# A change to a kernel

A Trainium2 kernel in Tile. Each change is traced through the code before it is run; then its result is given, and at the end why.

## The reference

~~~python
import numpy as np
import jax
import jax.numpy as jnp
def _softmax(x, axis=-1):
    return jax.nn.softmax(x, axis=axis)
def _gelu(x):
    return jax.nn.gelu(x, approximate=True)
def _silu(x):
    return jax.nn.silu(x)
def _sigmoid(x):
    return jax.nn.sigmoid(x)
def _layernorm(x, axis=-1, eps=1e-05):
    m = jnp.mean(x, axis=axis, keepdims=True)
    v = jnp.var(x, axis=axis, keepdims=True)
    return (x - m) / jnp.sqrt(v + eps)
def _scatter_add(tgt, idx, src, axis=0):
    return tgt.at[idx].add(src)
def _segment_sum(src, seg, n):
    return jax.ops.segment_sum(src, seg, n)
kernel_name = 'mk_adaln_d1_jaxref_r8_7e6d00'
def setup_inputs(seed: int=0):
    np.random.seed(seed)
    _w = jnp.asarray
    def _L0_attn_setup():
        import jax, jax.numpy as jnp
        import numpy as np
        B, S, D = (8, 256, 128)
        EPS = 1e-07
        def _loc_weights(steps):
            idx = jnp.arange(steps)
            location = jnp.abs(idx[None, :] - idx[:, None]).astype(jnp.float32)
            lw = 1.0 / (location + EPS) * (location != 0).astype(jnp.float32)
            return lw
        key = jax.random.key(seed)
        kx, kw = jax.random.split(key)
        x = jax.random.normal(kx, (B, S, D), dtype=jnp.float32)
        limit = float(np.sqrt(6.0 / (D + D)))
        W = jax.random.uniform(kw, (D, D), dtype=jnp.float32, minval=-limit, maxval=limit)
        b = jnp.zeros((D,), dtype=jnp.float32)
        return {'x': x, 'W': W, 'b': b}
    _L0_attn_in = _L0_attn_setup()
    def _L0_ffn_setup():
        import jax, jax.numpy as jnp
        import numpy as np
        D_MODEL, D_FF, N_EXPERTS, TOP_K = (128, 512, 8, 2)
        BATCH, SEQ = (2, 256)
        key = jax.random.key(seed)
        ks = jax.random.split(key, 10)
        s = 0.02
        return {'x': jax.random.normal(ks[0], (BATCH, SEQ, D_MODEL), jnp.float32), 'Wg': jax.random.normal(ks[1], (D_MODEL, N_EXPERTS), jnp.float32) * s, 'W1': jax.random.normal(ks[2], (N_EXPERTS, D_MODEL, D_FF), jnp.float32) * s, 'b1': jnp.zeros((N_EXPERTS, D_FF), jnp.float32), 'W2': jax.random.normal(ks[3], (N_EXPERTS, D_FF, D_MODEL), jnp.float32) * s, 'b2': jnp.zeros((N_EXPERTS, D_MODEL), jnp.float32), 'Ws1': jax.random.normal(ks[4], (D_MODEL, D_FF), jnp.float32) * s, 'bs1': jnp.zeros((D_FF,), jnp.float32), 'Ws2': jax.random.normal(ks[5], (D_FF, D_MODEL), jnp.float32) * s, 'bs2': jnp.zeros((D_MODEL,), jnp.float32)}
    _L0_ffn_in = _L0_ffn_setup()
    _L0_c = _w((lambda *s: np.random.randn(*s).astype(np.float32) * 0.05)(8, 128))
    _L0_wmod = _w((lambda *s: np.random.randn(*s).astype(np.float32) * 0.05)(128, 6 * 128) * 128 ** (-0.5))
    _d = {'L0_attn_x': _L0_attn_in['x'], 'L0_attn_W': _L0_attn_in['W'], 'L0_attn_b': _L0_attn_in['b'], 'L0_ffn_Wg': _L0_ffn_in['Wg'], 'L0_ffn_W1': _L0_ffn_in['W1'], 'L0_ffn_b1': _L0_ffn_in['b1'], 'L0_ffn_W2': _L0_ffn_in['W2'], 'L0_ffn_b2': _L0_ffn_in['b2'], 'L0_ffn_Ws1': _L0_ffn_in['Ws1'], 'L0_ffn_bs1': _L0_ffn_in['bs1'], 'L0_ffn_Ws2': _L0_ffn_in['Ws2'], 'L0_ffn_bs2': _L0_ffn_in['bs2'], 'L0_c': _L0_c, 'L0_wmod': _L0_wmod}
    _x0 = _d['L0_attn_x']
    _d['L0_attn_x'] = jax.random.normal(jax.random.fold_in(jax.random.key(seed), 1), (8, 1024, 128), dtype=_x0.dtype)
    del _x0
    return _d
def reference(L0_attn_x, L0_attn_W, L0_attn_b, L0_ffn_Wg, L0_ffn_W1, L0_ffn_b1, L0_ffn_W2, L0_ffn_b2, L0_ffn_Ws1, L0_ffn_bs1, L0_ffn_Ws2, L0_ffn_bs2, L0_c, L0_wmod):
    def _L0_attn_ref(x, W, b):
        import jax, jax.numpy as jnp
        import numpy as np
        B, S, D = (8, 256, 128)
        EPS = 1e-07
        def _loc_weights(steps):
            idx = jnp.arange(steps)
            location = jnp.abs(idx[None, :] - idx[:, None]).astype(jnp.float32)
            lw = 1.0 / (location + EPS) * (location != 0).astype(jnp.float32)
            return lw
        steps = x.shape[1]
        x_tran = jnp.matmul(x, W) + b
        weights = jnp.einsum('bsd,btd->bst', x_tran, x)
        lw = _loc_weights(steps)
        weights = jnp.exp(jnp.tanh(weights * lw))
        off_diag = 1.0 - jnp.eye(steps, dtype=weights.dtype)
        weights = weights * off_diag
        weights = weights / (jnp.sum(weights, axis=-1, keepdims=True) + EPS)
        return jnp.matmul(weights, x)
    def _L0_ffn_ref(x, Wg, W1, b1, W2, b2, Ws1, bs1, Ws2, bs2):
        import jax, jax.numpy as jnp
        import numpy as np
        D_MODEL, D_FF, N_EXPERTS, TOP_K = (128, 512, 8, 2)
        BATCH, SEQ = (2, 256)
        B, S, D = x.shape
        xf = x.reshape(B * S, D)
        T = B * S
        logits = xf @ Wg
        top_vals, top_idx = jax.lax.top_k(logits, TOP_K)
        top_w = jax.nn.softmax(top_vals, axis=-1)
        combine = jnp.zeros((T, N_EXPERTS), x.dtype).at[jnp.arange(T)[:, None], top_idx].add(top_w)
        h = jax.nn.relu(jnp.einsum('td,edf->tef', xf, W1) + b1)
        sparse = jnp.einsum('te,tef,efd->td', combine, h, W2)
        sparse = sparse + combine @ b2
        shared = jax.nn.relu(xf @ Ws1 + bs1) @ Ws2 + bs2
        out = sparse + shared
        return out.reshape(B, S, D)
    x = L0_attn_x
    mod = (_silu(L0_c) @ L0_wmod).reshape(L0_c.shape[0], 6, 1, -1)
    sa, ca, ga, sb, cb, gb = (mod[:, 0], mod[:, 1], mod[:, 2], mod[:, 3], mod[:, 4], mod[:, 5])
    ga = (2 * (ga >= 0) - 1) * jnp.maximum(jnp.abs(ga), 0.25)
    gb = (2 * (gb >= 0) - 1) * jnp.maximum(jnp.abs(gb), 0.25)
    h = _layernorm(x, axis=-1) * (1 + ca) + sa
    x = x + ga * _L0_attn_ref(h, L0_attn_W, L0_attn_b)
    h = _layernorm(x, axis=-1) * (1 + cb) + sb
    x = x + gb * _L0_ffn_ref(h, L0_ffn_Wg, L0_ffn_W1, L0_ffn_b1, L0_ffn_W2, L0_ffn_b2, L0_ffn_Ws1, L0_ffn_bs1, L0_ffn_Ws2, L0_ffn_bs2)
    return x
_drawn_inputs = setup_inputs
def setup_inputs(seed=0):
    import zlib
    import numpy as np
    out = dict(_drawn_inputs(seed))
    spreads = {'L0_attn_b': (0.0, 0.8),
     'L0_ffn_b1': (0.0, 0.8),
     'L0_ffn_b2': (0.0, 0.462),
     'L0_ffn_bs1': (0.0, 0.8),
     'L0_ffn_bs2': (0.0, 0.336)}
    factors = {'L0_attn_W': 8.0,
     'L0_ffn_Wg': 2.872,
     'L0_ffn_W1': 5.207,
     'L0_ffn_W2': 4.073,
     'L0_ffn_Ws1': 3.706,
     'L0_ffn_Ws2': 2.849}
    for name, (base, spread) in spreads.items():
        noise = np.random.default_rng([zlib.crc32(name.encode()), seed]).standard_normal(out[name].shape)
        drawn = base * np.exp(spread * noise) if base else spread * noise
        out[name] = jnp.asarray(drawn.astype(out[name].dtype))
    for name, factor in factors.items():
        out[name] = (out[name] * factor).astype(out[name].dtype)
    return out
~~~

## The kernel

This version passes the check below.

~~~python
from contextlib import ExitStack
import concourse.bass as bass
import concourse.tile as tile
from concourse import mybir
from concourse.masks import make_identity
from concourse._compat import with_exitstack
F32 = mybir.dt.float32
F32R = mybir.dt.float32r
BF16 = mybir.dt.bfloat16
I32 = mybir.dt.int32
AF = mybir.ActivationFunctionType
ALU = mybir.AluOpType
AX = mybir.AxisListType
PSUM = bass.MemoryType.PSUM
DRAM = bass.MemoryType.DRAM
LN_EPS = 1e-5
ATT_EPS = 1e-7
FLOOR = 0.25
LOWEST = -3.0e38
MAGIC = 0x5F3759DF
NOWHERE = 1 << 20
@with_exitstack
def kernel_body(
    ctx: ExitStack,
    tc: tile.TileContext,
    x: bass.AP,
    W: bass.AP,
    b_attn: bass.AP,
    Wg: bass.AP,
    W1: bass.AP,
    b1: bass.AP,
    W2: bass.AP,
    b2: bass.AP,
    Ws1: bass.AP,
    bs1: bass.AP,
    Ws2: bass.AP,
    bs2: bass.AP,
    c: bass.AP,
    wmod: bass.AP,
    out: bass.AP,
):
    nc = tc.nc
    B, S, D = x.shape
    E, _, DFF = W1.shape
    P = 128
    K = 2
    assert D == P
    NB = S // P
    H = 512
    NH = S // H
    HB = H // P
    FC = DFF // P
    G = 256
    GB = G // P
    NTOK = B * S
    CAP = NTOK + G
    NT = (NTOK * K + E * (G - 1)) // G
    R = D + 2
    NROW = E * CAP + G
    O_B1, O_W2 = 2 * DFF, 2 * DFF + FC
    O_B2 = O_W2 + FC * D
    WR = O_B2 + D
    PE, POOL = mybir.EngineType.PE, mybir.EngineType.Pool
    const = ctx.enter_context(tc.tile_pool(name="const", bufs=1))
    p1 = ctx.enter_context(tc.tile_pool(name="p1", bufs=1))
    p2 = ctx.enter_context(tc.tile_pool(name="p2", bufs=2))
    p3 = ctx.enter_context(tc.tile_pool(name="p3", bufs=3))
    p4 = ctx.enter_context(tc.tile_pool(name="p4", bufs=4))
    p8 = ctx.enter_context(tc.tile_pool(name="p8", bufs=8))
    small = ctx.enter_context(tc.tile_pool(name="small", bufs=2))
    dram = ctx.enter_context(tc.tile_pool(name="dram", bufs=1, space=DRAM))
    ps_mm = ctx.enter_context(tc.tile_pool(name="ps_mm", bufs=3, space=PSUM))
    ps_av = ctx.enter_context(tc.tile_pool(name="ps_av", bufs=3, space=PSUM))
    ps_tp = ctx.enter_context(tc.tile_pool(name="ps_tp", bufs=2, space=PSUM))
    def bank_mm(name: str):
        return ps_mm.tile([P, H], F32, tag="mm", name=name)
    def bank_av(name: str):
        return ps_av.tile([P, H], F32, tag="av", name=name)
    def bank_tp(name: str):
        return ps_tp.tile([P, H], F32, tag="tp", name=name)
    rows_d = dram.tile([NROW, R], F32, name="rows_d")
    res_d = dram.tile([NTOK * K, D], F32, name="res_d")
    wblk_d = dram.tile([E * P, WR], F32, name="wblk_d")
    mod_d = dram.tile([B, 6 * D], F32, name="mod_d")
    lw1_d = dram.tile([2 * S], F32, name="lw1_d")
    lwx_d = dram.tile([P * 2 * S], F32, name="lwx_d")
    wblk_v = wblk_d.rearrange("(e p) c -> e p c", p=P)
    NV = E * FC + FC + 1 + B
    R_BS1, R_BA, R_C = E * FC, E * FC + FC, E * FC + FC + 1
    vrows = const.tile([NV, P], F32, name="vrows")
    nc.scalar.dma_start(vrows[R_C:NV, :], c)
    nc.scalar.dma_start(vrows[0:R_BS1, :], b1.rearrange("e (f p) -> (e f) p", p=P))
    nc.scalar.dma_start(vrows[R_BS1:R_BA, :], bs1.rearrange("(f p) -> f p", p=P))
    nc.scalar.dma_start(vrows[R_BA:R_C, :], b_attn.rearrange("(o p) -> o p", o=1))
    x1s = [const.tile([P, NB, D], F32, name=f"x1_{b}") for b in range(B)]
    def load_x(b: int):
        nc.sync.dma_start(x1s[b], x[b].rearrange("(n p) d -> p n d", p=P))
    load_x(0)
    wmod_sb = p4.tile([P, 6 * D], F32, tag="wt", name="wmod_sb")
    nc.sync.dma_start(wmod_sb, wmod)
    W_sb = p4.tile([P, D], F32, tag="sh", name="W_sb")
    nc.scalar.dma_start(W_sb, W)
    ident = const.tile([P, P], F32, name="ident")
    make_identity(nc, ident)
    offdiag = const.tile([P, P], F32, name="offdiag")
    nc.gpsimd.memset(offdiag, 1.0)
    nc.gpsimd.affine_select(
        out=offdiag,
        in_=offdiag,
        compare_op=ALU.not_equal,
        fill=0.0,
        base=0,
        pattern=[[-1, P]],
        channel_multiplier=1,
    )
    LOFF = S - P
    LN = LOFF + S
    LW = 2 * S
    LC = LW // P
    off_i = p4.tile([P, LC], I32, tag="sh", name="off_i")
    nc.gpsimd.iota(off_i, pattern=[[1, LC]], base=-S, channel_multiplier=LC)
    off = p4.tile([P, LC], F32, tag="sh", name="off")
    lw1 = p4.tile([P, LC], F32, tag="sh", name="lw1")
    nc.vector.tensor_copy(off, off_i)
    nc.vector.scalar_tensor_tensor(off, off, -1.0, off, op0=ALU.mult, op1=ALU.max)
    nc.vector.tensor_scalar_add(lw1, off, ATT_EPS)
    nc.vector.reciprocal(lw1, lw1)
    nc.vector.scalar_tensor_tensor(lw1, off, 0.0, lw1, op0=ALU.not_equal, op1=ALU.mult)
    nc.scalar.dma_start(lw1_d.rearrange("(p c) -> p c", c=LC), lw1)
    nc.scalar.dma_start(
        lwx_d.rearrange("(p w) -> p w", w=LW), lw1_d.partition_broadcast(P)
    )
    lw = const.tile([P, LN], F32, name="lw")
    nc.scalar.dma_start(
        lw,
        lwx_d[P : P + P * (LW - 1)].rearrange("(p w) -> p w", w=LW - 1)[:, 0:LN],
    )
    pcol = bank_tp("pcol")
    nc.tensor.transpose(pcol[:, :NV], vrows, ident[:NV, :NV])
    cols = const.tile([P, NV], F32, name="cols")
    nc.vector.tensor_copy(cols, pcol[:, :NV])
    siluT = const.tile([P, B], F32, name="siluT")
    nc.scalar.activation(siluT, cols[:, R_C:NV], AF.Exp, scale=-1.0)
    nc.vector.tensor_scalar_add(siluT, siluT, 1.0)
    nc.vector.reciprocal(siluT, siluT)
    nc.vector.tensor_mul(siluT, siluT, cols[:, R_C:NV])
    def floored(g, sgn):
        nc.vector.tensor_scalar(sgn, g, 0.0, 2.0, op0=ALU.is_ge, op1=ALU.mult)
        nc.vector.tensor_scalar_add(sgn, sgn, -1.0)
        nc.vector.scalar_tensor_tensor(g, g, -1.0, g, op0=ALU.mult, op1=ALU.max)
        nc.vector.scalar_tensor_tensor(g, g, FLOOR, sgn, op0=ALU.max, op1=ALU.mult)
    sbc = p4.tile([P, P], F32, tag="sh", name="sbc")
    nc.vector.tensor_copy(sbc, siluT[:, 0:1].to_broadcast([P, P]))
    pm0 = bank_tp("pm0")[:, : 2 * D]
    nc.tensor.matmul(pm0, sbc, wmod_sb[:, 0 : 2 * D], start=True, stop=True)
    mod0 = p4.tile([P, 2, D], F32, tag="sh", name="mod0")
    nc.vector.tensor_copy(mod0[:, 0, :], pm0[:, 0:D])
    nc.vector.tensor_scalar_add(mod0[:, 1, :], pm0[:, D : 2 * D], 1.0)
    mrow = p3.tile([B, 6, D], F32, tag="hid", name="mrow")
    for j in range(2):
        pm = bank_tp(f"pm_{j}")
        nc.tensor.matmul(
            pm[:B, : 3 * D],
            siluT,
            wmod_sb[:, 3 * j * D : 3 * (j + 1) * D],
            start=True,
            stop=True,
        )
        nc.vector.tensor_copy(
            mrow[:, 3 * j : 3 * (j + 1), :].rearrange("b j d -> b (j d)"),
            pm[:B, : 3 * D],
        )
    msgn = p4.tile([B, D], F32, tag="sh", name="msgn")
    for j in (1, 4):
        nc.vector.tensor_scalar_add(mrow[:, j, :], mrow[:, j, :], 1.0)
    for j in (2, 5):
        floored(mrow[:, j, :], msgn)
    nc.sync.dma_start(mod_d, mrow.rearrange("b j d -> b (j d)"))
    mods = {}
    def load_mod(b: int):
        t = p2.tile([P, 5, D], F32, tag="mod", name=f"mod_{b}")
        nc.sync.dma_start(
            t.rearrange("p j d -> p (j d)"), mod_d[b, 0 : 5 * D].partition_broadcast(P)
        )
        mods[b] = t
    load_mod(0)
    gb = const.tile([P, B, D], F32, name="gb")
    nc.sync.dma_start(gb, mod_d[:, 5 * D : 6 * D].partition_broadcast(P))
    def split(hi, lo, src):
        nc.scalar.copy(hi, src)
        nc.vector.tensor_sub(lo, src, hi.bitcast(F32))
    W_hi = const.tile([P, D], F32R, name="W_hi")
    W_lo = const.tile([P, D], F32R, name="W_lo")
    split(W_hi, W_lo, W_sb)
    def normalize(dst, src, kind: str, name: str):
        st = small.tile([P, NB, nc.vector.BN_STATS_DIM], F32, tag=f"st{kind}", name=f"st_{name}")
        mv = small.tile([P, NB, nc.vector.BN_AGGR_DIM], F32, tag=f"mv{kind}", name=f"mv_{name}")
        for i in range(NB):
            nc.vector.bn_stats(st[:, i, :], src[:, i, :])
            nc.vector.bn_aggr(mv[:, i, :], st[:, i, :])
        v = small.tile([P, NB], F32, tag=f"v{kind}", name=f"v_{name}")
        nc.vector.tensor_scalar_add(v, mv[:, :, 1], LN_EPS)
        y = small.tile([P, NB], F32, tag=f"y{kind}", name=f"y_{name}")
        a = small.tile([P, NB], F32, tag=f"a{kind}", name=f"a_{name}")
        yi, vi = y.bitcast(I32), v.bitcast(I32)
        nc.vector.tensor_scalar(yi, vi, 1, None, op0=ALU.arith_shift_right)
        nc.vector.tensor_scalar(yi, yi, -1, MAGIC, op0=ALU.mult, op1=ALU.add)
        for _ in range(3):
            nc.vector.tensor_mul(a, y, y)
            nc.vector.scalar_tensor_tensor(a, a, -0.5, v, op0=ALU.mult, op1=ALU.mult)
            nc.vector.scalar_tensor_tensor(y, a, 1.5, y, op0=ALU.add, op1=ALU.mult)
        nc.vector.scalar_tensor_tensor(
            a, mv[:, :, 0], -1.0, y, op0=ALU.mult, op1=ALU.mult
        )
        for i in range(NB):
            nc.scalar.activation(
                dst[:, i, :],
                src[:, i, :],
                AF.Identity,
                bias=a[:, i : i + 1],
                scale=y[:, i : i + 1],
            )
    def transposed(hi, lo, src, name: str):
        n = hi.shape[-1] // P
        for g in range(0, n, HB):
            m = min(HB, n - g)
            pt = bank_tp(f"pt_{name}_{g}")
            for i in range(m):
                nc.tensor.transpose(pt[:, i * P : (i + 1) * P], src(g + i), ident)
            part = slice(g * P, (g + m) * P)
            split(hi[:, part], lo[:, part], pt[:, : m * P])
    def product3(acc, a_hi, a_lo, b_hi, b_lo):
        nc.tensor.matmul(acc, a_hi, b_hi, start=True, stop=False)
        nc.tensor.matmul(acc, a_hi, b_lo, start=False, stop=False)
        nc.tensor.matmul(acc, a_lo, b_hi, start=False, stop=True)
    hs, hTs, qTs, pavs, wts, openers = {}, {}, {}, {}, {}, {}
    QB = 3
    def norm1(b: int):
        mod = mods[b] if b else mod0
        eng = nc.gpsimd if b else nc.vector
        h = p2.tile([P, NB, D + 1], F32, tag="h", name=f"h_{b}")
        hd = h[:, :, 0:D]
        nc.gpsimd.memset(h[:, :, D : D + 1], 1.0)
        normalize(hd, x1s[b], "a", f"a{b}")
        eng.tensor_mul(hd, hd, mod[:, 1:2, :].to_broadcast([P, NB, D]))
        eng.tensor_add(hd, hd, mod[:, 0:1, :].to_broadcast([P, NB, D]))
        hs[b] = h
    def turn_h(b: int):
        h = hs[b]
        hT = p1.tile([P, 2, S], F32R, tag="hT", name=f"hT_{b}")
        transposed(hT[:, 0, :], hT[:, 1, :], lambda i: h[:, i, 0:D], f"h{b}")
        hTs[b] = hT
    def queries(b: int):
        hT = hTs[b]
        qT = p1.tile([P, 2, S], F32R, tag="qT", name=f"qT_{b}")
        for g in range(NH):
            q = slice(g * H, (g + 1) * H)
            pq = bank_mm(f"pq_{b}_{g}")
            product3(pq, W_hi, W_lo, hT[:, 0, q], hT[:, 1, q])
            ba = cols[:, R_BA : R_BA + 1]
            nc.scalar.activation(qT[:, 0, q], pq, AF.Identity, bias=ba)
            nc.vector.scalar_tensor_tensor(
                qT[:, 1, q],
                pq,
                ba,
                qT[:, 0, q].bitcast(F32),
                op0=ALU.add,
                op1=ALU.subtract,
            )
        qTs[b] = qT
    def scores(b: int, n: int):
        hT, qT = hTs[b], qTs[b]
        wt = p4.tile([P, S], F32, tag="wt", name=f"wt_{b}_{n}")
        keys = slice(n * P, (n + 1) * P)
        for g in range(NH):
            q = slice(g * H, (g + 1) * H)
            psc = bank_mm(f"psc_{b}_{n}_{g}")
            product3(psc, hT[:, 0, keys], hT[:, 1, keys], qT[:, 0, q], qT[:, 1, q])
            l0 = g * H - n * P + LOFF
            nc.vector.tensor_mul(wt[:, q], psc, lw[:, l0 : l0 + H])
        nc.scalar.activation(wt, wt, AF.Tanh)
        nc.scalar.activation(wt, wt, AF.Exp)
        nc.vector.tensor_mul(wt[:, keys], wt[:, keys], offdiag)
        wts[b, n] = wt
    def attend(b: int, n: int):
        h, wt = hs[b], wts.pop((b, n))
        if n == 0:
            pavs[b] = [bank_av(f"pav_{b}_{i}") for i in range(0, NB, QB)]
        for i in range(NB):
            o = (i % QB) * (D + 1)
            opens = n == 0 and i % QB == 0
            with ExitStack() as after:
                if n == 0 and not opens:
                    after.enter_context(tc.issue_after(openers[b, i // QB]))
                mm = nc.tensor.matmul(
                    pavs[b][i // QB][:, o : o + D + 1],
                    wt[:, i * P : (i + 1) * P],
                    h[:, n, :],
                    start=opens,
                    stop=(n == NB - 1 and i in (QB - 1, 2 * QB - 1, NB - 1)),
                )
            if opens:
                openers[b, i // QB] = mm.ins
    def attended(b: int):
        mod, x1 = mods[b], x1s[b]
        for j, pa in enumerate(pavs.pop(b)):
            m = min(QB, NB - j * QB)
            pv = pa[:, : m * (D + 1)].rearrange("p (i d) -> p i d", d=D + 1)
            den = small.tile([P, QB], F32, tag="den", name=f"den_{b}_{j}")
            nc.vector.tensor_scalar_add(den[:, :m], pv[:, :, D], ATT_EPS)
            nc.vector.reciprocal(den[:, :m], den[:, :m])
            av = p4.tile([P, QB, D], F32, tag="sh", name=f"av_{b}_{j}")
            for i in range(m):
                nc.vector.scalar_tensor_tensor(
                    av[:, i, :],
                    pv[:, i, 0:D],
                    den[:, i : i + 1],
                    mod[:, 2, :],
                    op0=ALU.mult,
                    op1=ALU.mult,
                )
            xp = x1[:, j * QB : j * QB + m, :]
            nc.vector.tensor_add(xp, xp, av[:, :m, :])
    Wgx = const.tile([P, 2, E], F32R, name="Wgx")
    ws1 = const.tile([P, 2, DFF], F32R, name="ws1")
    ws2 = const.tile([P, FC, D], F32, name="ws2")
    rank = const.tile([P, NB, E], F32, name="rank")
    ecap = const.tile([P, NB, E], F32, name="ecap")
    before = const.tile([P, P], BF16, name="before")
    ones = const.tile([P, P], BF16, name="ones")
    cum = const.tile([P, 2, NB + 1, E], BF16, name="cum")
    bs2x = const.tile([2, G], F32R, name="bs2x")
    ones2 = const.tile([2, P], F32R, name="ones2")
    pad = const.tile([P, GB, R], F32, name="pad")
    first = const.tile([P, E], F32, name="first")
    wrow = const.tile([P, E], F32, name="wrow")
    upto = const.tile([P, E, E], F32, name="upto")
    t_f = const.tile([P, 1], F32, name="t_f")
    def row_group(ins):
        tc.add_to_no_dep_group("rows", ins)
    def row_writer(ins):
        tc.declare_no_dep(ins, group="rows", reason="each writes rows of its own")
        row_group(ins)
    def iota_f32(dst, pattern, base, mult, name: str):
        t = p4.tile(list(dst.shape), I32, tag="sh", name=name)
        nc.gpsimd.iota(t, pattern=pattern, base=base, channel_multiplier=mult)
        nc.vector.tensor_copy(dst, t)
    def routing_constants():
        Wg_sb = p4.tile([P, E], F32, tag="sh", name="Wg_sb")
        nc.sync.dma_start(Wg_sb, Wg)
        split(Wgx[:, 0, :], Wgx[:, 1, :], Wg_sb)
        iota_f32(rank, [[0, NB], [-1, E]], E, 0, "rank_i")
        iota_f32(ecap, [[0, NB], [CAP, E]], 0, 0, "ecap_i")
        iota_f32(first, [[CAP, E]], -E * CAP, G, "first_i")
        iota_f32(wrow, [[P, E]], 0, 0, "wrow_i")
        iota_f32(t_f, [[0, 1]], 0, 1, "t_i")
        nc.gpsimd.memset(upto, 1.0)
        nc.gpsimd.affine_select(
            out=upto,
            in_=upto,
            compare_op=ALU.is_ge,
            fill=0.0,
            base=0,
            pattern=[[1, E], [-1, E]],
            channel_multiplier=0,
        )
        nc.gpsimd.memset(ones, 1.0)
        nc.gpsimd.affine_select(
            out=before,
            in_=ones,
            compare_op=ALU.is_gt,
            fill=0.0,
            base=0,
            pattern=[[1, P]],
            channel_multiplier=-1,
        )
        nc.gpsimd.memset(cum, 0.0)
        nc.gpsimd.memset(pad, 0.0)
        nc.gpsimd.memset(pad.bitcast(I32)[:, :, D : D + 1], NOWHERE)
        w = nc.sync.dma_start(
            rows_d[E * CAP : NROW, :].rearrange("(p n) d -> p n d", n=GB), pad
        )
        row_writer(w.ins)
    def mixture_constants():
        w1f = p4.tile([P, DFF], F32, tag="sh", name="ws1_f")
        nc.sync.dma_start(w1f, Ws1)
        split(ws1[:, 0, :], ws1[:, 1, :], w1f)
        nc.sync.dma_start(ws2, Ws2.rearrange("(f p) d -> p f d", p=P))
        nc.gpsimd.memset(ones2.bitcast(F32), 1.0)
        bf = p4.tile([1, G], F32, tag="sh", name="bs2_f")
        for i in range(GB):
            nc.sync.dma_start(
                bf[:, i * D : (i + 1) * D], bs2.rearrange("(o d) -> o d", o=1)
            )
        blo = p4.tile([1, G], F32R, tag="sh", name="bs2_lo")
        split(bs2x[0:1, :], blo, bf)
        nc.sync.dma_start(bs2x[1:2, :].bitcast(F32), blo.bitcast(F32))
        nc.sync.dma_start(
            wblk_v[:, :, O_B1:O_W2].rearrange("e p f -> p e f"),
            cols[:, 0:R_BS1].rearrange("p (e f) -> p e f", f=FC),
        )
        for e in range(E):
            nc.sync.dma_start(
                wblk_v[e, :, O_W2:O_B2].rearrange("p (f d) -> p f d", d=D),
                W2[e].rearrange("(f p) d -> p f d", p=P),
            )
            nc.sync.dma_start(wblk_v[e, :, O_B2:WR], b2[e].partition_broadcast(P))
            f = p4.tile([P, DFF], F32, tag="sh", name=f"w1f_{e}")
            nc.sync.dma_start(f, W1[e])
            s = p3.tile([P, 2, DFF], F32R, tag="hid", name=f"w1s_{e}")
            split(s[:, 0, :], s[:, 1, :], f)
            nc.sync.dma_start(
                wblk_v[e, :, 0:O_B1], s.rearrange("p j f -> p (j f)").bitcast(F32)
            )
    def first_of_largest(v, name: str):
        m = small.tile([P, NB], F32, tag=f"m{name[0]}", name=f"m_{name}")
        nc.vector.tensor_reduce(m, v, AX.X, ALU.max)
        oh = small.tile([P, NB, E], F32, tag=f"oh{name[0]}", name=f"oh_{name}")
        nc.vector.tensor_tensor(
            oh, v, m.unsqueeze(2).to_broadcast([P, NB, E]), ALU.is_equal
        )
        nc.vector.tensor_mul(oh, oh, rank)
        r = small.tile([P, NB], F32, tag="r", name=f"r_{name}")
        nc.vector.tensor_reduce(r, oh, AX.X, ALU.max)
        nc.vector.tensor_tensor(
            oh, oh, r.unsqueeze(2).to_broadcast([P, NB, E]), ALU.is_equal
        )
        return m, oh
    h2Ts, sts, lgTs, picks, plis = {}, {}, {}, {}, {}
    def norm2(b: int):
        mod = mods[b]
        st = p2.tile([P, NB, K, R], F32, tag="stage", name=f"stage_{b}")
        hd = st[:, :, 0, 0:D]
        normalize(hd, x1s[b], "f", f"f{b}")
        nc.vector.tensor_mul(hd, hd, mod[:, 4:5, :].to_broadcast([P, NB, D]))
        nc.vector.tensor_add(hd, hd, mod[:, 3:4, :].to_broadcast([P, NB, D]))
        nc.scalar.copy(st[:, :, 1, 0:D], hd)
        nc.gpsimd.iota(
            st.bitcast(I32)[:, :, :, D],
            pattern=[[K * P, NB], [1, K]],
            base=b * S * K,
            channel_multiplier=K,
        )
        sts[b] = st
    def turn_m(b: int):
        st = sts[b]
        h2T = p3.tile([P, 2, S], F32R, tag="big", name=f"h2T_{b}")
        transposed(h2T[:, 0, :], h2T[:, 1, :], lambda i: st[:, i, 0, 0:D], f"m{b}")
        h2Ts[b] = h2T
    def logits(b: int):
        h2T = h2Ts[b]
        lgTs[b] = []
        for g in range(NH):
            q = slice(g * H, (g + 1) * H)
            pgT = bank_tp(f"pgT_{b}_{g}")[: 2 * E, :]
            for j in range(2):
                nc.tensor.matmul(
                    pgT,
                    Wgx.rearrange("p j e -> p (j e)"),
                    h2T[:, j, q],
                    start=(j == 0),
                    stop=(j == 1),
                )
            lg = p4.tile([2 * E, H], F32, tag="sh", name=f"lgT_{b}_{g}")
            nc.scalar.copy(lg, pgT)
            lgTs[b].append(lg)
    def pick(b: int):
        lgT = lgTs.pop(b)
        plg = bank_tp(f"plg_{b}")[:, : NB * 2 * E].rearrange("p (n e) -> p n e", e=2 * E)
        for i in range(NB):
            nc.tensor.transpose(
                plg[:, i, :],
                lgT[i // HB][:, (i % HB) * P : (i % HB + 1) * P],
                ident[: 2 * E, : 2 * E],
            )
        lg = small.tile([P, NB, E], F32, tag="lg", name=f"lg_{b}")
        nc.scalar.copy(lg, plg[:, :, E : 2 * E])
        nc.vector.tensor_add(lg, plg[:, :, 0:E], lg)
        m1, oh1 = first_of_largest(lg, f"1_{b}")
        nc.vector.scalar_tensor_tensor(lg, oh1, LOWEST, lg, op0=ALU.mult, op1=ALU.add)
        m2, oh2 = first_of_largest(lg, f"2_{b}")
        ohs = small.tile([P, NB, E], BF16, tag="ohs", name=f"ohs_{b}")
        nc.vector.tensor_add(ohs, oh1, oh2)
        cm, nx = cum[:, b % 2], cum[:, (b + 1) % 2]
        for i in range(NB):
            nc.vector.tensor_add(cm[:, i + 1, :], cm[:, i, :], ohs[:, i, :])
        nc.vector.tensor_copy(nx[:, 0, :], cm[:, NB, :])
        st = sts[b]
        w1, w2 = st[:, :, 0, D + 1], st[:, :, 1, D + 1]
        nc.vector.tensor_sub(m2, m2, m1)
        nc.scalar.activation(m2, m2, AF.Exp)
        nc.vector.tensor_scalar_add(m1, m2, 1.0)
        nc.vector.reciprocal(w1, m1)
        nc.vector.tensor_mul(w2, m2, w1)
        picks[b] = oh1, oh2, ohs
    def place(b: int):
        oh1, oh2, ohs = picks.pop(b)
        cm = cum[:, b % 2]
        ppl = bank_tp(f"ppl_{b}")[:, : NB * E]
        nc.tensor.matmul(
            ppl, before, ohs.rearrange("p n e -> p (n e)"), start=True, stop=False
        )
        nc.tensor.matmul(
            ppl, ones, cm[:, 0:NB, :].rearrange("p n e -> p (n e)"), start=False, stop=True
        )
        pl = small.tile([P, NB, E], F32, tag="pl", name=f"pl_{b}")
        nc.vector.tensor_add(pl, ppl.rearrange("p (n e) -> p n e", e=E), ecap)
        plf = small.tile([P, NB, K], F32, tag="plf", name=f"plf_{b}")
        pk = small.tile([P, NB, E], F32, tag="pk", name=f"pk_{b}")
        for k, oh in enumerate((oh1, oh2)):
            nc.vector.tensor_mul(pk, pl, oh)
            nc.vector.tensor_reduce(plf[:, :, k], pk, AX.X, ALU.add)
        pli = small.tile([P, NB, K], I32, tag="pli", name=f"pli_{b}")
        nc.vector.tensor_copy(pli, plf)
        plis[b] = pli
    def scatter(b: int, blocks):
        st, pli = sts[b], plis[b]
        for i in blocks:
            for k in range(K):
                s = nc.gpsimd.indirect_dma_start(
                    out=rows_d,
                    out_offset=bass.IndirectOffsetOnAxis(ap=pli[:, i, k : k + 1], axis=0),
                    in_=st[:, i, k, :],
                    in_offset=None,
                    bounds_check=NROW - 1,
                    oob_is_err=False,
                )
                row_writer(s.ins)
    def full_tiles(b: int):
        return max(0, -((E * (G - 1) - K * S * (b + 1)) // G))
    tabs, started = {}, {}
    tile_stage = []
    def table(b: int, n: int):
        last = b == B - 1
        assert n <= P
        pn = bank_tp(f"pn_{b}")[:, :E]
        nc.tensor.matmul(pn, ones, cum[:, (b + 1) % 2, 0, :], start=True, stop=True)
        def vec(tag: str, dt=F32, w: int = E):
            return small.tile([P, w], dt, tag=f"t_{tag}", name=f"t_{tag}_{b}")
        cnt = vec("cnt")
        nc.vector.tensor_copy(cnt, pn)
        if last:
            ends = vec("ends", I32)
            nc.vector.tensor_add(ends, cnt, ecap[:, 0, :])
            for e in range(E):
                r = nc.sync.value_load(
                    ends[0:1, e : e + 1], min_val=e * CAP, max_val=e * CAP + NTOK
                )
                w = nc.sync.dma_start(
                    rows_d[bass.ds(r, G), :].rearrange("(p n) d -> p n d", n=GB), pad
                )
                row_writer(w.ins)
        ni = vec("ni", I32)
        nc.vector.tensor_scalar_add(ni, cnt, float(G - 1 if last else 0))
        nc.vector.tensor_scalar(
            ni, ni, G.bit_length() - 1, None, op0=ALU.arith_shift_right
        )
        left = vec("left")
        nc.vector.tensor_copy(left, ni)
        done = started.get("done")
        if done is not None:
            nc.vector.tensor_sub(left, left, done)
        ee = small.tile([P, E, E], F32, tag="t_ee", name=f"t_ee_{b}")
        nc.vector.tensor_mul(ee, upto, left.unsqueeze(1).to_broadcast([P, E, E]))
        end = vec("end")
        nc.vector.tensor_reduce(end, ee, AX.X, ALU.add)
        beg = vec("beg")
        nc.vector.tensor_sub(beg, end, left)
        here, past = vec("here"), vec("past")
        nc.vector.tensor_scalar(here, beg, t_f, None, op0=ALU.is_le)
        nc.vector.tensor_scalar(past, end, t_f, None, op0=ALU.is_le)
        nc.vector.tensor_sub(here, here, past)
        row = vec("row")
        if done is None:
            nc.vector.tensor_scalar_mul(row, beg, -1.0)
        else:
            nc.vector.tensor_sub(row, done, beg)
        nc.vector.scalar_tensor_tensor(
            row, row, float(G), first, op0=ALU.mult, op1=ALU.add
        )
        nc.vector.tensor_mul(row, row, here)
        sel = vec("sel", F32, 2)
        nc.vector.tensor_reduce(sel[:, 0:1], row, AX.X, ALU.add)
        nc.vector.tensor_scalar_add(sel[:, 0:1], sel[:, 0:1], float(E * CAP))
        nc.vector.tensor_mul(here, here, wrow)
        nc.vector.tensor_reduce(sel[:, 1:2], here, AX.X, ALU.add)
        tt = vec("tt", I32, 2)
        nc.vector.tensor_copy(tt, sel)
        if not last:
            new = vec("new")
            nc.vector.tensor_scalar(new, beg, -1.0, float(n), op0=ALU.mult, op1=ALU.add)
            nc.vector.scalar_tensor_tensor(
                new, new, 0.0, left, op0=ALU.max, op1=ALU.min
            )
            if done is not None:
                nc.vector.tensor_add(new, new, done)
            started["done"] = new
        for i in range(n):
            tabs[len(tile_stage)] = tt, i
            tile_stage.append(b)
    xrs, wbs, rhTs, hids = {}, {}, {}, {}
    XR = [(p8, "xr")] * 8
    WB = [(p3, "wb")] * 3
    XR_END = XR + [(p2, "h")] * 2
    WB_END = WB + [(p1, "hT"), (p1, "qT"), (p2, "stage"), (p2, "stage")]
    def fetch_rows(t: int):
        tt, i = tabs[t]
        r = nc.sync.value_load(tt[i : i + 1, 0:1], min_val=0, max_val=E * CAP)
        bufs = XR_END if tile_stage[t] == B - 1 else XR
        pool, tag = bufs[t % len(bufs)]
        xr = pool.tile([P, GB, R], F32, tag=tag, name=f"xr_{t}")
        w = nc.sync.dma_start(
            xr, rows_d[bass.ds(r, G), :].rearrange("(p n) d -> p n d", n=GB)
        )
        row_group(w.ins)
        xrs[t] = xr
    def fetch_weights(t: int):
        tt, i = tabs[t]
        r = nc.sync.value_load(tt[i : i + 1, 1:2], min_val=0, max_val=(E - 1) * P)
        bufs = WB_END if tile_stage[t] == B - 1 else WB
        pool, tag = bufs[t % len(bufs)]
        wb = pool.tile([P, WR], F32R, tag=tag, name=f"wb_{t}")
        nc.sync.dma_start(wb.bitcast(F32), wblk_d[bass.ds(r, P), :])
        wbs[t] = wb
    def turn(t: int):
        hT = p4.tile([P, 2, G], F32R, tag="rhT", name=f"rhT_{t}")
        xr = xrs[t]
        transposed(hT[:, 0, :], hT[:, 1, :], lambda i: xr[:, i, 0:D], f"r{t}")
        rhTs[t] = hT
    def up(name: str, w, hT_hi, hT_lo, bias):
        hid = p3.tile([P, FC, G], F32, tag="hid", name=f"hid_{name}")
        for f in range(0, FC, 2):
            pu = bank_mm(f"pu_{name}_{f}").rearrange("p (k g) -> p k g", k=2)
            for k in range(2):
                fs = slice((f + k) * P, (f + k + 1) * P)
                product3(pu[:, k, :], w[:, 0, fs], w[:, 1, fs], hT_hi, hT_lo)
            for k in range(2):
                nc.scalar.activation(
                    hid[:, f + k, :], pu[:, k, :], AF.Relu, bias=bias(f + k)
                )
        return hid
    def down(acc, hid, w, opened: bool):
        for i in range(GB):
            o = slice(i * P, (i + 1) * P)
            for f in range(FC):
                nc.tensor.matmul(
                    acc[:, o],
                    hid[:, f, o],
                    w[:, f, :],
                    start=(f == 0 and not opened),
                    stop=(f == FC - 1 and (i == GB - 1 or not opened)),
                )
    def up_routed(t: int):
        hT, wb = rhTs.pop(t), wbs[t]
        hids[t] = up(
            f"r{t}",
            wb[:, 0:O_B1].rearrange("p (j f) -> p j f", j=2),
            hT[:, 0, :],
            hT[:, 1, :],
            lambda f: wb.bitcast(F32)[:, O_B1 + f : O_B1 + f + 1],
        )
    def down_routed(t: int):
        xr, hid, wf = xrs.pop(t), hids.pop(t), wbs.pop(t).bitcast(F32)
        pd = bank_tp(f"pd_r{t}")[:, :G]
        down(pd, hid, wf[:, O_W2:O_B2].rearrange("p (f d) -> p f d", d=D), False)
        y = p3.tile([P, GB, D], F32, tag="ry", name=f"ry_{t}")
        nc.vector.tensor_add(
            y,
            pd.rearrange("p (i d) -> p i d", d=D),
            wf[:, O_B2:WR].unsqueeze(1).to_broadcast([P, GB, D]),
        )
        nc.vector.tensor_mul(
            y, y, xr[:, :, D + 1 : D + 2].to_broadcast([P, GB, D])
        )
        for i in range(GB):
            s = nc.gpsimd.indirect_dma_start(
                out=res_d,
                out_offset=bass.IndirectOffsetOnAxis(
                    ap=xr.bitcast(I32)[:, i, D : D + 1], axis=0
                ),
                in_=y[:, i, :],
                in_offset=None,
                bounds_check=NTOK * K - 1,
                oob_is_err=False,
            )
            tc.declare_no_dep(s.ins, group="res", reason="each writes rows of its own")
            tc.add_to_no_dep_group("res", s.ins)
    def up_shared(b: int, r: int):
        h2T = h2Ts[b]
        q = slice(r * G, (r + 1) * G)
        hids[b, r] = up(
            f"s{b}_{r}",
            ws1,
            h2T[:, 0, q],
            h2T[:, 1, q],
            lambda f: cols[:, R_BS1 + f : R_BS1 + f + 1],
        )
    def down_shared(b: int, r: int):
        pd = bank_tp(f"pd_s{b}_{r}")[:, :G]
        nc.tensor.matmul(pd, ones2, bs2x, start=True, stop=False)
        down(pd, hids.pop((b, r)), ws2, True)
        t = p3.tile([P, GB, D], F32, tag="ry", name=f"sh_{b}_{r}")
        nc.vector.tensor_mul(
            t,
            pd.rearrange("p (i d) -> p i d", d=D),
            gb[:, b : b + 1, :].to_broadcast([P, GB, D]),
        )
        xp = x1s[b][:, r * GB : (r + 1) * GB, :]
        nc.gpsimd.tensor_add(xp, xp, t)
    units = []
    at = {"unit": 0, "rows": 0, "weights": 0, "turn": 0, "down": 0}
    def share(b: int):
        units.extend((b, r) for r in range(S // G))
    def tiles(n: int):
        k = sum(1 for u in units if isinstance(u, int))
        units.extend(range(k, k + n))
    def ahead(what: str, upto: int, do, ready):
        while at[what] < min(upto, len(units)):
            u = units[at[what]]
            if isinstance(u, int):
                if not ready(u):
                    break
                do(u)
            at[what] += 1
    def fetch():
        i = at["unit"]
        ahead("rows", i + 5, fetch_rows, lambda t: t in tabs)
        ahead("weights", i + 4, fetch_weights, lambda t: t in tabs)
    def fill(n: int):
        for _ in range(n):
            i = at["unit"]
            fetch()
            ahead("turn", i + 3, turn, lambda t: t in xrs)
            if i < len(units):
                u = units[i]
                up_routed(u) if isinstance(u, int) else up_shared(*u)
                at["unit"] += 1
            if at["down"] < i:
                u = units[at["down"]]
                down_routed(u) if isinstance(u, int) else down_shared(*u)
                at["down"] += 1
    def combine(b: int):
        x1 = x1s[b]
        y = p3.tile([P, NB, K, D], F32, tag="big", name=f"res_{b}")
        src = res_d[b * S * K : (b + 1) * S * K, :]
        nc.sync.dma_start(
            y.rearrange("p n k d -> p n (k d)"),
            src.rearrange("(n p k) d -> p n (k d)", p=P, k=K),
        )
        u = y[:, :, 0, :]
        nc.gpsimd.tensor_add(u, u, y[:, :, 1, :])
        nc.vector.tensor_mul(u, u, gb[:, b : b + 1, :].to_broadcast([P, NB, D]))
        nc.vector.tensor_add(u, u, x1)
        nc.sync.dma_start(out[b].rearrange("(n p) d -> p n d", p=P), u)
    quota = {1: 2, 2: 4, 3: 8, 4: 10, 5: 10, 6: 10, 7: 8}
    held = {3: 6, 4: 6, 5: 6, 6: 7, 7: 7}
    with tc.manual_schedule(engines={PE, POOL}):
        norm1(0)
        turn_h(0)
        queries(0)
        routing_constants()
        mixture_constants()
        sent = 0
        for b in range(B):
            if b + 1 < B:
                load_x(b + 1)
                load_mod(b + 1)
            steps = {4: turn_m, 5: logits, 6: pick, 7: place} if b else {}
            if b == 1:
                share(0)
                share(1)
            elif 3 <= b < B - 2:
                tiles(held[b])
                share(b - 1)
            elif b >= B - 2:
                tiles(held[b])
            lo = 8 if b == 1 else 0
            for n in range(NB + 2):
                if n < NB:
                    scores(b, n)
                if n == NB and b + 1 < B:
                    turn_h(b + 1)
                if n == NB + 1 and b + 1 < B:
                    queries(b + 1)
                if n >= 2:
                    attend(b, n - 2)
                if n == 0 and b:
                    norm2(b - 1)
                if n == 1 and b >= 3:
                    k = full_tiles(b - 2) - sent
                    table(b - 2, k)
                    sent += k
                if n in steps:
                    steps[n](b - 1)
                if n == 3 and b + 1 < B:
                    norm1(b + 1)
                if b and n >= 8:
                    scatter(b - 1, range((n - 8) * 3, (n - 7) * 3))
                if b > 1 and n == 0:
                    scatter(b - 2, range(6, NB))
                if b and n >= lo:
                    m = NB + 2 - lo
                    k = quota[b] * (n - lo + 1) // m - quota[b] * (n - lo) // m
                    fill(k)
            attended(b)
        b = B - 1
        norm2(b)
        scatter(b - 1, range(6, NB))
        k = full_tiles(b - 1) - sent
        table(b - 1, k)
        sent += k
        tiles(sent - sum(1 for u in units if isinstance(u, int)))
        fill(5)
        turn_m(b)
        fill(1)
        logits(b)
        fill(1)
        pick(b)
        fill(2)
        place(b)
        scatter(b, range(NB))
        fill(len(units) - at["unit"])
        table(b, NT - sent)
        tiles(NT - sent)
        for b in range(B - 3, B):
            share(b)
        fill(len(units) + 1 - at["unit"])
        for b in range(B):
            combine(b)
_INS = [
    "L0_attn_x",
    "L0_attn_W",
    "L0_attn_b",
    "L0_ffn_Wg",
    "L0_ffn_W1",
    "L0_ffn_b1",
    "L0_ffn_W2",
    "L0_ffn_b2",
    "L0_ffn_Ws1",
    "L0_ffn_bs1",
    "L0_ffn_Ws2",
    "L0_ffn_bs2",
    "L0_c",
    "L0_wmod",
]
_OUTS = [((8, 1024, 128), "float32")]
def kernel(**inputs):
    import numpy as _np
    import concourse.bacc as _bacc
    import concourse.tile as _tile
    from concourse import mybir as _mybir
    from concourse.bass_utils import run_bass_kernel_spmd as _run
    nc = _bacc.Bacc("TRN2", target_bir_lowering=False, num_devices=1)
    arrays, args = {}, []
    for name in _INS:
        a = _np.ascontiguousarray(inputs[name])
        arrays[f"in_{name}_dram"] = a
        args.append(nc.dram_tensor(f"in_{name}_dram", a.shape, _mybir.dt.from_np(a.dtype), kind="ExternalInput").ap())
    for i, (shape, dtype) in enumerate(_OUTS):
        dt = _mybir.dt.from_np(_np.dtype(dtype))
        args.append(nc.dram_tensor(f"out_{i}_dram", shape, dt, kind="ExternalOutput").ap())
    with _tile.TileContext(nc) as tc:
        kernel_body(tc, *args)
    r = _run(nc, [arrays], core_ids=[0])
    got = tuple(r.results[0][f"out_{i}_dram"] for i in range(len(_OUTS)))
    return got[0]
~~~

## The check

Each version is built for the chip and then run in the instruction-level simulator with its race detector on. The run must end, and the outputs must be finite and agree with the reference within bounds. A version can fail by a data race, a semaphore race, a deadlock, NaN or inf, wrong values, a read of memory that it has not written, or a refusal by the build. The simulator fills memory that was never written with NaN and refuses most reads of bytes that still belong to an earlier tile. Tile gives a tile its slot at its first write; tiles of one tag take their slots in the order in which the code first writes them, while other ready work may be reordered; a deadlock over slots is found when the kernel is built.

## Change 1, to the kernel above

~~~diff
--- before.py
+++ after.py
@@ -708,12 +708,13 @@
         xp = x1s[b][:, r * GB : (r + 1) * GB, :]
         nc.gpsimd.tensor_add(xp, xp, t)
     units = []
-    at = {"unit": 0, "rows": 0, "weights": 0, "turn": 0, "down": 0}
-    def share(b: int):
-        units.extend((b, r) for r in range(S // G))
-    def tiles(n: int):
-        k = sum(1 for u in units if isinstance(u, int))
-        units.extend(range(k, k + n))
+    tiles = iter(range(NT))
+    QS = S // G
+    for b, n in enumerate((0, 6, 6, 6, 19 + 12)):
+        units += [(b, r) for r in range(QS)] + [t for _, t in zip(range(n), tiles)]
+    units += list(tiles) + [(b, r) for b in range(5, B) for r in range(QS)]
+    at = {"rows": 0, "weights": 0, "turn": 0, "up": 0, "down": 0, "call": 0}
+    called = {}
     def ahead(what: str, upto: int, do, ready):
         while at[what] < min(upto, len(units)):
             u = units[at[what]]
@@ -723,18 +724,24 @@
                 do(u)
             at[what] += 1
     def fetch():
-        i = at["unit"]
-        ahead("rows", i + 5, fetch_rows, lambda t: t in tabs)
+        i = at["up"]
+        at["call"] += 1
+        ahead("rows", i + 6, fetch_rows, lambda t: t in tabs)
         ahead("weights", i + 4, fetch_weights, lambda t: t in tabs)
+        for t in xrs:
+            called.setdefault(t, at["call"])
     def fill(n: int):
         for _ in range(n):
-            i = at["unit"]
+            i = at["up"]
             fetch()
-            ahead("turn", i + 3, turn, lambda t: t in xrs)
+            ahead(
+                "turn", i + 3, turn, lambda t: t in xrs and called[t] + 2 <= at["call"]
+            )
+            ahead("turn", i + 1, turn, lambda t: True)
             if i < len(units):
                 u = units[i]
                 up_routed(u) if isinstance(u, int) else up_shared(*u)
-                at["unit"] += 1
+                at["up"] += 1
             if at["down"] < i:
                 u = units[at["down"]]
                 down_routed(u) if isinstance(u, int) else down_shared(*u)
@@ -752,8 +759,13 @@
         nc.vector.tensor_mul(u, u, gb[:, b : b + 1, :].to_broadcast([P, NB, D]))
         nc.vector.tensor_add(u, u, x1)
         nc.sync.dma_start(out[b].rearrange("(n p) d -> p n d", p=P), u)
-    quota = {1: 2, 2: 4, 3: 8, 4: 10, 5: 10, 6: 10, 7: 8}
-    held = {3: 6, 4: 6, 5: 6, 6: 7, 7: 7}
+    plan = {
+        0: (0,) * 10,
+        1: (0, 0, 0, 0, 0, 0, 0, 0, 1, 1),
+        2: (0, 1, 0, 1, 0, 0, 1, 0, 1, 0),
+        3: (1, 0, 1, 0, 0, 1, 1, 1, 1, 1),
+        7: (1, 1, 1, 1, 1, 1, 1, 1, 1, 1),
+    }
     with tc.manual_schedule(engines={PE, POOL}):
         norm1(0)
         turn_h(0)
@@ -765,16 +777,7 @@
             if b + 1 < B:
                 load_x(b + 1)
                 load_mod(b + 1)
-            steps = {4: turn_m, 5: logits, 6: pick, 7: place} if b else {}
-            if b == 1:
-                share(0)
-                share(1)
-            elif 3 <= b < B - 2:
-                tiles(held[b])
-                share(b - 1)
-            elif b >= B - 2:
-                tiles(held[b])
-            lo = 8 if b == 1 else 0
+            steps = {4: turn_m, 5: logits, 6: pick, 8: place} if b else {}
             for n in range(NB + 2):
                 if n < NB:
                     scores(b, n)
@@ -784,9 +787,11 @@
                     queries(b + 1)
                 if n >= 2:
                     attend(b, n - 2)
+                if b > 1 and n == 0:
+                    scatter(b - 2, range(6, NB))
                 if n == 0 and b:
                     norm2(b - 1)
-                if n == 1 and b >= 3:
+                if n == 0 and b >= 3:
                     k = full_tiles(b - 2) - sent
                     table(b - 2, k)
                     sent += k
@@ -796,20 +801,15 @@
                     norm1(b + 1)
                 if b and n >= 8:
                     scatter(b - 1, range((n - 8) * 3, (n - 7) * 3))
-                if b > 1 and n == 0:
-                    scatter(b - 2, range(6, NB))
-                if b and n >= lo:
-                    m = NB + 2 - lo
-                    k = quota[b] * (n - lo + 1) // m - quota[b] * (n - lo) // m
-                    fill(k)
+                fetch()
+                fill(plan.get(b, (1,) * 10)[n])
             attended(b)
         b = B - 1
+        scatter(b - 1, range(6, NB))
         norm2(b)
-        scatter(b - 1, range(6, NB))
         k = full_tiles(b - 1) - sent
         table(b - 1, k)
         sent += k
-        tiles(sent - sum(1 for u in units if isinstance(u, int)))
         fill(5)
         turn_m(b)
         fill(1)
@@ -819,12 +819,8 @@
         fill(2)
         place(b)
         scatter(b, range(NB))
-        fill(len(units) - at["unit"])
         table(b, NT - sent)
-        tiles(NT - sent)
-        for b in range(B - 3, B):
-            share(b)
-        fill(len(units) + 1 - at["unit"])
+        fill(len(units) + 1 - at["up"])
         for b in range(B):
             combine(b)
 _INS = [
~~~

### Trace

**Step 1. Hunks in order.**
- Units: `share()` and `tiles()` become a list built once; `at` gains `up` and `call`, and `called` is new.
- `fetch`: rows look ahead `i + 6` (was 5) into tag `xr`, 8 slots; it records a call number per fetched tile.
- `fill`: `turn` waits two fetch calls, then a forced `turn` for unit `i`; tags `rhT`, `tp`.
- `plan` replaces `quota` and `held`.
- Loop: `place` moves from step 7 to step 8; `scatter(b - 2, range(6, NB))` moves before `norm2`; `table` moves from n = 1 to n = 0; `fetch()` runs at each n.
- Tail: `scatter` goes before `norm2`; the drain before `table(b, NT - sent)` disappears, so tiles of an earlier table are still open there. Tags `xr`, `h`, `wb`, `hT`, `qT`, `stage`.

**Step 2. Is the list complete?** NT = (16384 + 2040) // 256 = 71 and QS = 4. `zip(range(n), tiles)` exhausts the range first, so no tile is swallowed. Positions: 0-3 share 0; 4-7 share 1; 8-13 t0-5; 14-17 share 2; 18-23 t6-11; 24-27 share 3; 28-33 t12-17; 34-37 share 4; 38-68 t18-48; 69-90 t49-70; 91-102 shares 5-7. That is 103 units, each tile and share once. No surviving line calls `tiles(...)`, `share(...)` or reads `at["unit"]`, `lo`, `held`.

**Step 3. Does every fill find its tile in `tabs`?** `full_tiles(b)` gives 8b + 1: 9, 17, 25, 33, 41, 49 for b = 1 to 6.
- b=1: units 0, 1. b=2: units 2-5. b=3: seven fills, units 6-12, so t0-t4; the table holds t0-8.
- b=4: units 13-22, t5 to t10; the table holds up to t16.
- b=5: 23-32, up to t16 of 24. b=6: 33-42, up to t22 of 32. b=7: 43-52, up to t32 of 40.
- Tail: 5+1+1+2 fills, units 53-61, t33-41 of 48. Then `fill(104 - 62)` covers units 62-102 and one extra trip for the last down.

The forced `turn` needs `xrs[t]`; `fetch` has already run rows to `i + 5`, and `t in tabs` holds for each. `called[t]` is set in the same `fetch`, before the lambda reads it, so no KeyError arises.

**Step 4. Are shared units ready?** `up_shared` reads `h2Ts[b]`, made at iteration b+1, n=4. Share 1 first runs at b=2, n=6 (unit 4). Share 2 runs at b=4, n=1-4, with h2T_2 from b=3. Share 3 runs in b=5 and share 4 in b=6, n=1-4, each one iteration after its transpose. Tag `big` has 3 slots: h2T_5 (b=6) needs share 2 finished in b=4; h2T_6 (b=7) needs share 3 from b=5; h2T_7 (tail) needs share 4 from b=6. All releases are earlier in the code. `x1s[b]` is added to by `down_shared` only after `norm2(b)`.

**Step 5. Are the rows read by a fetch written?** A table for block b-2 promises only full tiles counted through b-2. Scatter of b-2 covers blocks 0-2 at n=8, 3-5 at n=9, and 6-7 at the next n=0. With the table now at n=0, the line `scatter(b - 2, range(6, NB))` must come first, and the diff puts it above `norm2` and `table`. The tail has the same order: `scatter(b - 1, range(6, NB))`, then `table(b - 1, k)`. Fetches are only added to the group by `row_group`, not declared free of dependencies, so they keep their ordering after earlier row writers.

**Step 6. `place` at step 8.** The `if n in steps` line runs before the scatter at n = 8, so `plis[b - 1]` exists. `cum` slice for b-1 stays intact until the next `pick`, one iteration later. The table at n=0 of iteration b reads `cum[:, (b-1) % 2, 0, :]`, written by `pick(b-2)` in iteration b-1. The total is the right one and is not yet replaced.

**Step 7. Does the undrained tail race on `rows_d`?** At `table(7, 22)`, up = 62; t42-48 are still open. The pad writes go to rows `ends[e]` and beyond and are declared independent of fetches already in flight. Those fetches read full tiles, rows below the count of block 6, and `ends` is at or above that count. The bytes are disjoint. Later fetches, of t47 onward for rows, come after the pads in code and wait for them.

**Step 8. Table slots.** `tt` has two slots, and tt of table 7 takes that of table 5 (t33-40). At fill i = 61 rows reach unit 66 and weights unit 64 = t44, so t40 has been read. Middle case: tt of table 5 at b=7 replaces that of table 3 (t17-24); the last weights before it reach unit 45 = t25. Table 4 replaces table 2 (t9-16) at up = 33, already past t16. Every reader is earlier in the code.

**Step 9. Slot cycles with the deeper lookahead.** After a fill, down = up - 1, so row tiles from up-1 to up+5 are live: 7 of 8 `xr`. Weights from up-1 to up+3 make 5 against 3 slots. The fourth load then waits for a down emitted later. Does that close a cycle? The load sits on SP, outside `manual_schedule(engines={PE, POOL})`, and needs only down(t-3), which precedes up(t) in PE order; other ready SP work may pass it. The extra `fetch()` does not raise this bound. `rhT`: units i to i+2, 3 of 4. PSUM tag `tp` is written first by PE in code order, and each bank's evacuation depends only on earlier instructions.

**Step 10. Borrowed tags.** For t49-70: `t % 10` puts t49 in `h` (slot of h_6), t50-57 in `xr`, t58 in `h` (slot of h_7); all attends are over. `t % 7`: t49-51 use `wb`, t52 hT, t53 qT, t54-55 `stage`, t56 `wb`. wb_54 and wb_55 follow stage_6 and stage_7, whose scatters are already emitted. wb_59 returns to the hT slot; it is fetched at the call for t56, after down of t52. Slot sizes do not grow: 6672 bytes of weights against 8192 and 8320.

**Step 11. Pool order.** Moving scatter before `norm2` on Pool adds no wait on later work: the scatter needs `pli` and the stage of b-2, both complete, while stage b-1 needs the slot of b-3, whose last scatter was issued one iteration earlier. `norm2` writes a different slot from the one being scattered.

**Step 12. Weighing.** No fault was followed to an end. The riskiest access is the pad write of `table(b, NT - sent)` with row fetches of t42-46 possibly outstanding; `nc.vector.tensor_add(ends, cnt, ecap[:, 0, :])` keeps it beyond every full tile. The residual risk is a scheduler cycle over `wb`, or a register limit on SP, which the printed lines do not show. The forecast is a pass.

Verdict before the run: it passes the check (chance of passing: 86 in 100).

### Result

The version passed the check.

## Why change 1 passed

A near version produced NaN or inf:

~~~text
NonfiniteError: res_d_88 has 65536 nan elements, 25%
~~~

From that version to this one:

~~~diff
--- before.py
+++ after.py
@@ -712,6 +712,5 @@
     QS = S // G
     for b, n in enumerate((0, 6, 6, 6, 19 + 12)):
-        units += [(b, r) for r in range(QS)] + [t for t, _ in zip(tiles, range(n))]
-    last_full = len(units)
+        units += [(b, r) for r in range(QS)] + [t for _, t in zip(range(n), tiles)]
     units += list(tiles) + [(b, r) for b in range(5, B) for r in range(QS)]
     at = {"rows": 0, "weights": 0, "turn": 0, "up": 0, "down": 0, "call": 0}
~~~

The place where it could most easily break is the unit list: with `[t for _, t in zip(range(n), tiles)]` in it, the list must still hold each of the 71 tiles exactly once. `zip` asks its first argument first. With `range(n)` first, an exhausted range stops the call before `tiles` is advanced, so the next group starts at the next tile. This rule is Python's, applied to the printed code.

The near version wrote `zip(tiles, range(n))`. Each of the five calls then took a tile and dropped it when the range ended, the n = 0 call included: t0, t7, t14, t21 and t53. That left 66 tiles. `down_routed` is the only writer of `res_d`, so rows routed to a lost tile stayed unwritten, and the simulator fills such memory with NaN.

The message fits. `combine` reads S * K = 2048 rows of 128, which is 262144 elements; 65536 is 25% of them and equals 512 rows, two tiles of G = 256. That is likely one block's read missing two whole tiles, such as t0 and t7 for block 0; the message does not name the tiles. In the passing version t49-70 come from `list(tiles)`, and no tile is missing.

The trace in hindsight. The forecast was right. Step 2 decided it: "exhausts the range first, so no tile is swallowed", with 103 units counted, which is the exact line the near version gets wrong. Recounted against the code: NT 71, unit positions, `full_tiles` 9 to 49, the fills per iteration, the tail's 42 trips, table slots, borrowed tags and 6672 bytes all agree. Step 5 overstates one need: `table(b - 2, k)` reads no row of `rows_d`, and the old place of the scatter would still stand above the new `fetch()`, so the scatter has to precede the fetches, not the table. Step 9 rested on a guess about the builder, that other ready SP work "may pass it", and step 7 on how no-dependency groups treat fetches in flight. The pass shows only the outcome for this build and simulator: no slot cycle over `wb` and no reported race on `rows_d`. The chip was not run.

To carry over. When a change draws groups from a shared iterator with `zip`, check which argument is asked first: the iterator placed first loses one item per group, so count the items handed out against the total.
